# A change to a kernel

A Trainium2 kernel in raw Bass. Each change is traced through the code before it is run; then its result is given, and at the end why.

## The inputs

The reference program's inputs, by name, type and shape:

~~~text
L0_attn_a_x: float32 [2, 1024, 512]
L0_attn_a_w_in: float32 [2560, 512]
L0_attn_a_w_out: float32 [512, 512]
L0_attn_b_Wq1: float32 [512, 512]
L0_attn_b_Wq2: float32 [512, 512]
L0_attn_b_Wk: float32 [512, 512]
L0_attn_b_Wv: float32 [512, 512]
L0_attn_b_Wlam: float32 [512, 16]
L0_attn_b_Wo: float32 [512, 512]
L0_ffn_w_gate_up: float32 [4096, 512]
L0_ffn_w_proj: float32 [512, 2048]
~~~

## The kernel

This version passes the check below. Parts that the changes do not touch are left out, as marked.

~~~python
from contextlib import ExitStack
import concourse.bass as bass
from concourse import mybir
F32 = mybir.dt.float32
F32R = mybir.dt.float32r
BF16 = mybir.dt.bfloat16
F16 = mybir.dt.float16
ALU = mybir.AluOpType
ACT = mybir.ActivationFunctionType
AX = mybir.AxisListType
ds = bass.ds
P = 128
D = 512
NB, S = 2, 1024
NT = NB * S
BLK = 512
NBLK = NT // BLK
TPB = BLK // P
# ... lines 19 to 28 left out
UP = 1024.0
class Steps:
    def __init__(self, eng, sem, per=0, before=0, turn=0):
        self.eng, self.sem, self.per, self.before, self.turn, self.k = eng, sem, per, before, turn, 0
    def did(self, ins):
        ins.then_inc(self.sem, 1)
        self.k += 1
        return ins
    def value(self):
        return self.before + self.turn * self.per + self.k
    def settle(self):
        self.eng.wait_ge(self.sem, self.value())
NAMES = ("q", "k", "v", "a", "g")
COL = {n: i * D for i, n in enumerate(NAMES)}
NSTEP = NBLK * KT
NP = 3
PIECES = NSTEP * NP
DEPTH = 3
HPQ = TPB * (P // HD)
NORMS = [("in", 0, -9), ("in", 1, 0), ("in", 2, 1), ("mid", 0, 4), ("in", 3, 5), ("mid", 1, 8), ("mid", 2, 12),
         ("mid", 3, NSTEP)]
NORM_NTH = {(kind, blk): g for g, (kind, blk, _) in enumerate(NORMS)}
STATS_IN = {at: g for g, (_, _, at) in enumerate(NORMS)}
ROOT_IN = {at + 1: g for g, (_, _, at) in enumerate(NORMS)}
TURN_IN = {at + 2: g for g, (_, _, at) in enumerate(NORMS)}
OUT_IN = {KT * (i + 1): i for i in range(NBLK - 1)}
TURN_USES = []
for _s in range(-1, NSTEP):
    if _s in TURN_IN or _s == -1:
        _g = TURN_IN.get(_s, 0)
        TURN_USES += [("norm", _g, t) for t in range(TPB)]
    if _s in OUT_IN:
        TURN_USES += [("out", OUT_IN[_s], t) for t in range(TPB)]
def lows_by(g, t):
    return sum(TPB for n, (kind, _, _) in enumerate(NORMS) if kind == "mid" and n < g) + t + 1
class FeedForward:
    def __init__(self, nc, ctx, tag, core, gate_up, down, mem):
        sem = lambda n: ctx.enter_context(nc.semaphore(f"{tag}_{n}"))
        self.core, self.gu, self.wd, self.hT = core, gate_up, down, core["hT16"]
        self.h, self.hi, self.lo, self.sg, self.sq, self.acc, self.rinv = mem
        self.made_up, self.gated, self.hidden, self.squared, self.sq_added = (
            sem("made_up"), sem("gated"), sem("hidden"), sem("squared"), sem("sq_added"))
        self.summed, self.rooted, self.scaled, self.high, self.low = (
            sem("summed"), sem("rooted"), sem("scaled"), sem("high"), sem("low"))
        self.down, self.added, self.vec = sem("down"), sem("added"), sem("s_vec")
        self.halves_read = sem("halves_read")
# ... lines 75 to 93 stand in the diff
            between(m)
# ... lines 95 to 101 stand in the diff
            pe.wait_ge(self.low, j * MT + m + 1)
            if m == 0:
                if j == NBLK - 1:
                    pe.wait_ge(self.rooted, NBLK)
                    pe.wait_ge(self.hidden, NBLK * MT)
                elif j:
                    pe.wait_ge(self.added, j * TPB)
            for t in range(TPB):
                for half, src in enumerate((self.hi, self.lo)):
                    last = pe.matmul(self.down_bank(j, t), src[:, m * BLK + t * P:m * BLK + (t + 1) * P],
                                     self.wd[:, m * D:(m + 1) * D],
                                     start=(m + half == 0), stop=(m == MT - 1 and half == 1))
                if m == MT - 1:
# ... lines 115 to 121 stand in the diff
        n = i * MT + m
# ... lines 123 to 129 stand in the diff
        if n >= 2:
            act.wait_ge(self.sq_added, n - 1)
        act.activation(self.sq[m % 2], self.h[:, m * BLK:(m + 1) * BLK], ACT.Square).then_inc(self.squared, 1)
    def root(self, act, i):
# ... lines 134 to 140 stand in the diff
        if i and m < MT - 1:
            act.wait_ge(self.halves_read, (i - 1) * (MT - 1) + m + 1)
        elif i:
            act.wait_ge(self.down, i * TPB)
        act.activation(self.hi[:, m * BLK:(m + 1) * BLK], self.h[:, m * BLK:(m + 1) * BLK],
                       ACT.Copy).then_inc(self.high, 1)
    def gates(self, act, i, between=lambda m: None):
        for m in range(MT):
            self.gate(act, i, m)
            if m:
                self.square(act, i, m - 1)
            between(m)
        self.square(act, i, MT - 1)
    def add_square(self, dve, i, m):
        n = i * MT + m
        dve.wait_ge(self.squared, n + 1)
        if m == 0:
            if i:
                dve.wait_ge(self.summed, i)
            dve.tensor_copy(self.acc, self.sq[0]).then_inc(self.sq_added, 1)
        else:
            dve.wait_ge(self.sq_added, n)
# ... lines 163 to 169 stand in the diff
            self.hidden_unit(dve, i, m)
            if m:
                self.add_square(dve, i, m - 1)
            between(m)
        self.add_square(dve, i, MT - 1)
    def invert(self, dve, i):
        dve.wait_ge(self.rooted, i + 1)
        dve.reciprocal(self.rinv, self.rinv).then_inc(self.vec, 1)
        dve.wait_ge(self.vec, i + 1)
    def scale(self, dve, i, m):
        hm = self.h[:, m * BLK:(m + 1) * BLK]
        dve.tensor_tensor(hm, hm, self.rinv, ALU.mult).then_inc(self.scaled, 1)
    def low_half(self, dve, i, m):
        a, b = m * BLK, (m + 1) * BLK
        dve.wait_ge(self.high, i * MT + m + 1)
        dve.tensor_tensor(self.lo[:, a:b], self.h[:, a:b], self.hi[:, a:b], ALU.subtract).then_inc(self.low, 1)
    def halves(self, dve, i):
        self.invert(dve, i)
        for m in range(MT + 1):
            if m < MT:
                self.scale(dve, i, m)
            if m:
                self.low_half(dve, i, m - 1)
    def first_halves_and_second_block(self, dve, between=lambda m: None):
        self.invert(dve, 0)
        for m in range(MT + 1):
            if m < MT:
                self.scale(dve, 0, m)
            if m:
                self.low_half(dve, 0, m - 1)
                dve.wait_ge(self.low, m)
                self.hidden_unit(dve, 1, m - 1)
            if m > 1:
                self.add_square(dve, 1, m - 2)
            if m < MT:
                between(m)
        self.add_square(dve, 1, MT - 1)
    def add(self, dve, j, t):
        xt = self.core["x"][:, (j * TPB + t) * D:(j * TPB + t + 1) * D]
        dve.scalar_tensor_tensor(xt, self.down_bank(j, t), 1.0 / UP, xt, ALU.mult, ALU.add).then_inc(self.added, 1)
    def adds(self, dve, j):
        for t in range(TPB):
            dve.wait_ge(self.down, j * TPB + t + 1)
            self.add(dve, j, t)
LAST = NORM_NTH["mid", NBLK - 1]
FULL = {j: len(NORMS) + j for j in range(NBLK - 1)}
def phase_first(nc, core, x_in, w_inT, w_outT, w_guT, w_pT, wq1, wq2, wk):
    with ExitStack() as ctx:
        sem = lambda n: ctx.enter_context(nc.semaphore("a_" + n))
# ... lines 219 to 231 left out
        ff = FeedForward(nc, ctx, "f1", core, core["W"][:, 0:KT * 2 * HID], core["W"][:, KT * 2 * HID:], (
            win[:, 0:MT * BLK], parts[:, :].bitcast(F16), yo[:, :].bitcast(F16),
            [win[:, (MT + i) * BLK:(MT + i + 1) * BLK] for i in range(2)],
            [win[:, (MT + 2 + i) * BLK:(MT + 3 + i) * BLK] for i in range(2)], q_sb[:, :], qq[:, :]))
# ... lines 236 to 255 left out
        var_ready, root_ready, rows_ready, turned, kept, low_kept = (
            sem("var_ready"), sem("root_ready"), sem("rows_ready"), sem("turned"), sem("kept"), sem("low_kept"))
        vec, gp = sem("s_vec"), sem("s_gp")
        bank, x = core["banks"], core["x"]
# ... lines 260 to 262 left out
        def ring(s, j):
            return bank[(5 * s + j) % 4]
# ... lines 265 to 268 left out
        def turn_bank(g, t):
            at = 4 + t if g >= LAST else 6 + t % 2
            return bank[at].rearrange("p (k t) -> p k t", k=KT)
        def out_bank(i, t):
            return bank[4 + t if i == NBLK - 1 else 6 + t % 2]
# ... lines 274 to 309 left out
        def _(pe):
            def free(use):
                n = TURN_USES.index(use)
                before = [u for u in TURN_USES[:n] if u[2] % 2 == use[2] % 2]
                if before:
# ... lines 315 to 317 left out
                    elif NORMS[g][0] == "in":
                        pe.wait_ge(kept, g * TPB + t + 1)
                    else:
                        pe.wait_ge(low_kept, lows_by(g, t))
            def turn(g, t):
                if g < LAST:
                    free(("norm", g, t))
                elif g == LAST:
# ... lines 326 to 343 left out
            def project(s, j):
                i, c = divmod(s, KT)
                name = NAMES[j]
                if i == 0:
                    if c == 0:
                        pe.wait_ge(w_loaded[name], 16)
                    elif j == 0:
# ... lines 351 to 355 left out
                elif s:
                    if j == 0:
                        pe.wait_ge(dve_took, 2 * s - 1)
                    elif j == 1:
                        pe.wait_ge(act_took, 3 * s - 1)
                    elif j == 2:
# ... lines 362 to 370 left out
            def group(n):
# ... lines 372 to 374 left out
                pe.matmul(bank[5], core["groupones"][:, :], wabs[n % DEPTH], start=True,
                          stop=True).then_inc(group_summed, 1)
            def head_squares(s):
                pe.wait_ge(squared, s + 1)
                if s:
                    pe.wait_ge(q_scaled, s)
                for t in range(TPB):
                    heads = P // HD
                    last = pe.matmul(bank[4][:, t * heads:(t + 1) * heads], qq[:, t * P:(t + 1) * P],
                                     head_cols[:, :], start=True, stop=True)
                last.then_inc(sq_summed, 1)
            def spread(s):
                pe.wait_ge(spread_root, s + 1)
                for t in range(TPB):
                    last = pe.transpose(bank[4][:, t * P:(t + 1) * P], qq[:, t * P:(t + 1) * P], core["ident"][:, :])
                last.then_inc(spread_done, 1)
            pe.wait_ge(ident_ready, 1)
            for t in range(TPB):
                turn(0, t)
            pe.wait_ge(const_ready, 1)
            for s in range(NSTEP):
                project(s, 0)
                group(NP * s)
                project(s, 1)
                head_squares(s)
                project(s, 2)
                group(NP * s + 1)
                if s in OUT_IN:
                    for t in (0, 1):
                        output(OUT_IN[s], t)
                if s in TURN_IN:
                    for t in (0, 1):
                        turn(TURN_IN[s], t)
                project(s, 3)
                spread(s)
                if s in OUT_IN:
                    for t in (2, 3):
                        output(OUT_IN[s], t)
                if s in TURN_IN:
                    for t in (2, 3):
                        turn(TURN_IN[s], t)
                project(s, 4)
                group(NP * s + 2)
            def weights(m):
                if m < 2:
                    pe.wait_ge(dve_took, 2 * NSTEP - 1 + m)
                    pe.wait_ge(act_took, 3 * NSTEP - 1 + m)
                if m % 4 == 0:
                    pe.wait_ge(made, NP * (NSTEP - KT + 2 + m // 8) + m // 4 % 2 + 1)
            def gated_rest(m):
                if 3 <= m < 7:
# ... lines 426 to 431 stand in the diff
                        turn(FULL[j], (m - 7) // 2)
# ... lines 433 to 441 stand in the diff
            ff.up(pe, 2, between=turn_block(0))
            pe.wait_ge(kept, (FULL[0] + 1) * TPB)
            ff.finish(pe, 1, following=2)
            pe.wait_ge(low_kept, 4 * TPB)
            ff.up(pe, 3, between=turn_block(1))
            pe.wait_ge(kept, (FULL[1] + 1) * TPB)
            ff.finish(pe, 2, following=3)
            ff.finish(pe, 3, between=turn_block(2))
        @block.scalar
        def _(act):
            def load(n):
                s, j = divmod(n, NP)
                i, c = divmod(s, KT)
                if j < 2:
                    src = w_guT[i * P:(i + 1) * P, (2 * c + j) * D:(2 * c + j + 1) * D]
                else:
                    src = w_pT[(i * KT + c) * P:(i * KT + c + 1) * P, :]
                act.dma_start(stage[n % 2], src).then_inc(piece_loaded[n % 2], 16)
            def piece(n):
                act.wait_ge(piece_loaded[n % 2], 16 * (n // 2 + 1))
                if n >= DEPTH:
                    act.wait_ge(made, n - DEPTH + 1)
                act.activation(wabs[n % DEPTH], stage[n % 2], ACT.Abs).then_inc(w_abs, 1)
                act.activation(sign[n % DEPTH], stage[n % 2], ACT.Sign).then_inc(w_sign, 1)
                if n + 2 < PIECES:
                    act.wait_ge(w_sign, n + 1)
                    load(n + 2)
            def root(g):
                act.wait_ge(var_ready, g)
                act.activation(dev[g % 2][:, :], var[g % 2][:, :], ACT.Sqrt).then_inc(root_ready, 1)
            def keep(g, t):
                kind, blk = of(g)
                act.wait_ge(turned, g * TPB + t + 1)
                act.activation(half(blk, 0, t) if kind == "mid" else whole(blk, t), turn_bank(g, t),
                               ACT.Copy).then_inc(kept, 1)
            def first_root_of(t):
                act.wait_ge(first_var, t + 1)
                act.activation(dev[0][:, t:t + 1], var[0][:, t:t + 1], ACT.Sqrt).then_inc(first_root, 1)
            for t in range(2):
                first_root_of(t)
                load(t)
            keep(0, 0)
            for t in range(2, TPB):
                first_root_of(t)
                keep(0, t - 1)
            keep(0, TPB - 1)
            act.preload_act_table_set("sigmoid_and_others")
            act.wait_ge(const_ready, 1)
            for s in range(NSTEP):
# ... lines 491 to 510 left out
                act.activation(qq[:, :].rearrange("p (g d) -> p g d", d=HD),
                               inv_q[:, :].unsqueeze(2).to_broadcast([P, HPQ, HD]),
                               ACT.Sqrt).then_inc(spread_root, 1)
# ... lines 514 to 518 left out
                act.activation(ring(s, 3), ring(s, 3), ACT.Sigmoid, bias=core["two"][:, 0:1]).then_inc(sigmoided, 1)
# ... lines 520 to 534 left out
            def keep_block(j):
                def between(m):
# ... lines 537 to 540 left out
                return between
            ff.gates(act, 0, between=gated_rest)
# ... lines 543 to 550 left out
            for i in range(1, NBLK):
# ... lines 552 to 554 left out
                if i + 1 < NBLK:
                    ff.gates(act, i + 1, between=keep_block(i - 1))
# ... lines 557 to 560 left out
        def _(pool):
# ... lines 562 to 565 left out
            pool.memset(core["ones"][:, :], 1.0).then_inc(zeroed, 1)
# ... lines 567 to 585 left out
        def _(dve):
# ... lines 587 to 596 left out
            did(dve.memset(core["eps_up"][:, :], RMS_EPS / (UP * UP)))
# ... lines 598 to 600 left out
            def normal_stats(g):
# ... lines 602 to 611 left out
                did(dve.tensor_scalar(var[b][:, :], mv[b][:, 1:2 * TPB:2], LN_EPS,
                                      1.0 / (UP * UP) if kind == "mid" else 1.0, ALU.add, ALU.mult))
# ... lines 614 to 624 left out
            def keep_low(g, t):
                kind, blk = of(g)
                if kind == "mid":
                    dve.wait_ge(kept, g * TPB + t + 1)
                    dve.tensor_tensor(half(blk, 1, t), turn_bank(g, t), half(blk, 0, t),
                                      ALU.subtract).then_inc(low_kept, 1)
# ... lines 631 to 633 left out
            def quantise(n):
# ... lines 635 to 638 left out
                dve.tensor_scalar(sc[b], bank[5], 1.0 / GROUP, 1e-8, ALU.mult, ALU.max).then_inc(scaled, 1)
# ... lines 640 to 678 left out
            for s in range(NSTEP):
# ... lines 680 to 683 left out
                if g is not None:
# ... lines 685 to 687 left out
                did(dve.tensor_scalar(mean[:, :], bank[4][:, 0:HPQ], 1.0 / HD, RMS_EPS, ALU.mult, ALU.add))
# ... lines 689 to 692 left out
                if g is not None:
# ... lines 694 to 703 left out
                if g is not None:
# ... lines 705 to 717 left out
                dve.tensor_tensor(prefix[:, :], bank[4], q_sb[:, :], ALU.mult).then_inc(q_scaled, 1)
# ... lines 719 to 725 left out
                if g is not None:
# ... lines 727 to 742 left out
            def norm_block(j):
                def between(m):
# ... lines 745 to 750 left out
                return between
            ff.hidden_units(dve, 0, between=gated_rest)
            ff.first_halves_and_second_block(dve)
            for i in range(1, NBLK):
                ff.halves(dve, i)
                ff.adds(dve, i - 1)
                if i + 1 < NBLK:
                    ff.hidden_units(dve, i + 1, between=norm_block(i - 1))
# ... lines 759 to 762 left out
CQ = S // BLK
QT = S // P
HPT = P // HD
# ... lines 766 to 791 left out
    kind, n, last = name[:-1], int(name[-1]), r == TURNS - 1
# ... lines 793 to 810 left out
EPILOGUE = [("den", UNITS - 1, 1)]
EPILOGUE_BANKS = [7]
PLACES = [(u, i, place) for u in range(UNITS) for i in range(NS) for place in range(2)]
PART_AT, ENDING, STEADY = {}, {}, []
for _n, _at in enumerate(PLACES):
    _job = job_from(*_at)
    if _job:
        STEADY.append(_job)
        _parts = PARTS.get(_job[0], 1)
        for _part in range(_parts):
            assert PLACES[_n + _part] not in PART_AT, (_job, PLACES[_n + _part])
            PART_AT[PLACES[_n + _part]] = (_job, _part)
        ENDING[PLACES[_n + _parts - 1]] = _job
JOBS = PROLOGUE + STEADY + EPILOGUE
JOB_BANK = PROLOGUE_BANKS + [7] * len(STEADY) + EPILOGUE_BANKS
NTH = {job: n for n, job in enumerate(JOBS)}
assert len(NTH) == len(JOBS) == len(JOB_BANK)
ON_DVE = [job[0] in ("norm", "neg") for job in JOBS]
FREED_BY_DVE = [sum(ON_DVE[:n + 1]) for n in range(len(JOBS))]
FREED_BY_ACT = [n + 1 - FREED_BY_DVE[n] for n in range(len(JOBS))]
LAST_ON_BANK = [max([m for m in range(n) if JOB_BANK[m] == JOB_BANK[n]], default=None) for n in range(len(JOBS))]
def row_in(u, i):
    n = u * NS + i + LEAD
    return divmod(n, NR) if n < UNITS * NR else None
def out_in(u, i):
    r, w = divmod(u, 2)
    return (r - 1 + w, OUT_AT[w][i]) if i in OUT_AT[w] and 0 < r + w < TURNS else None
OUTS = [(r, two) for r in range(TURNS - 1) for two in range(QT // 2)]
PAIR_USES = [("row", *divmod(n, NR), a) for n in range(LEAD) for a in range(2)]
for _u in range(UNITS):
    for _i in range(NS):
        PAIR_USES += [("score", _u, _i, a) for a in range(2)]
        if row_in(_u, _i):
            PAIR_USES += [("row", *row_in(_u, _i), a) for a in range(2)]
        if out_in(_u, _i):
            PAIR_USES.append(("out", *out_in(_u, _i), 0))
PAIR_NTH = {use: n for n, use in enumerate(PAIR_USES)}
def summed_by(u, s):
    return sum(1 for t in range(NS) if STEPS[t][1]) * u + sum(1 for t in range(s + 1) if STEPS[t][1])
EARLIER_SUMS = summed_by(UNITS - 2, NS - 1)
def first_weights(sp, core, wq1, wq2, wk):
    by_rows = lambda w: w.rearrange("(k p) n -> p k n", p=P)[:, :, 0:P]
    own = lambda i: core["lent"][:, i * BLK:(i + 1) * BLK].rearrange("p (k n) -> p k n", k=KT)
    sp.dma_start(own(0), by_rows(wk)).then_inc(core["lent_loaded"][0], 16)
    for w, src in enumerate((wq1, wq2)):
        for j in range(HPT):
# ... lines 857 to 863 stand in the diff
        sem = lambda n: ctx.enter_context(nc.semaphore("b_" + n))
        sb = lambda n, w, dt=F32: ctx.enter_context(nc.sbuf_tensor("b_" + n, [P, w], dt))
        lent, lent_loaded = core["lent"], core["lent_loaded"]
        early, middle, down = sb("early", 8 * S), sb("middle", 8 * S), sb("down", 4 * S)
        totals, probs, rest = sb("totals", 2 * HPT * BLK), sb("probs", 2 * HPT * BLK), sb("rest", 3 * BLK)
        kT = [[early[:, w * S:(w + 1) * S], middle[:, w * S:(w + 1) * S]] for w in range(2)]
        qT = [[early[:, (2 + w) * S:(3 + w) * S], middle[:, (2 + w) * S:(3 + w) * S]] for w in range(2)]
        v_rows = [early[:, 4 * S:6 * S], middle[:, 4 * S:6 * S]]
        wv_all, spare = early[:, 6 * S:8 * S], [middle[:, 6 * S + i * BLK:6 * S + (i + 1) * BLK] for i in range(4)]
        wk_sl = [lent[:, 0:BLK], spare[0]]
        wq_sl = [[lent[:, (1 + w) * BLK:(2 + w) * BLK], spare[1 + w]] for w in range(2)]
        last_bias = sb("last_bias", BLK)
        bias = [spare[3].bitcast(BF16), last_bias[:, :].bitcast(BF16)]
        yT = [down[:, 0:S], sb("yT1", S)[:, :]]
        lamT = down[:, S:2 * S]
        y_part = [down[:, 2 * S + i * BLK:2 * S + (i + 1) * BLK] for i in range(2)]
        rden = [down[:, 3 * S + i * BLK:3 * S + (i + 1) * BLK] for i in range(2)]
        total = [totals[:, i * HPT * BLK:(i + 1) * HPT * BLK] for i in range(2)]
        prob = [probs[:, i * HPT * BLK:(i + 1) * HPT * BLK] for i in range(2)]
        wo_sl = [sb(f"wo{i}", D) for i in range(2)]
        lam_all = sb("lam_all", KT * HEADS)
        gu, wd = early[:, :].bitcast(BF16), down[:, :].bitcast(BF16)
        ff = FeedForward(nc, ctx, "f2", core, gu, wd, (
            middle[:, :], totals[:, :].bitcast(F16), probs[:, :].bitcast(F16),
            [lent[:, 0:BLK], lent[:, BLK:2 * BLK]], [lent[:, 2 * BLK:3 * BLK], rest[:, 0:BLK]],
            rest[:, BLK:2 * BLK], rest[:, 2 * BLK:3 * BLK]))
        ones_b, select = sb("ones_b", P, BF16), sb("select", QT)
        maxima = [sb(f"maxima{i}", HPT * QT * CQ) for i in range(2)]
        rounded, neg2, negT = sb("rounded", P, BF16), sb("neg2", P), sb("negT", P, BF16)
        after_part = sb("after_part", 2)
        ident_b, later_key, mask = sb("ident_b", P, BF16), sb("later_key", P, BF16), sb("mask", P)
        lam_dram = nc.dram_tensor("lam_rows", [HEADS, NT], F32).ap()
        wk_loaded, wo_loaded = [lent_loaded[0], sem("wk_loaded1")], [sem(f"wo_loaded{i}") for i in range(2)]
        wq_loaded = [[lent_loaded[1 + w], sem(f"wq_loaded{w}1")] for w in range(2)]
        late_added, late_var, late_root, late_ready = (
            sem("late_added"), sem("late_var"), sem("late_root"), sem("late_ready"))
        wv_loaded, lam_loaded = sem("wv_loaded"), sem("lam_loaded")
        lam_kept, lamT_loaded = sem("lam_kept"), sem("lamT_loaded")
        filled, fill_copied, fill_added = sem("filled"), sem("fill_copied"), sem("fill_added")
        row_done, row_max, neg_ready, bias_ready = (
            sem("row_done"), sem("row_max"), sem("neg_ready"), sem("bias_ready"))
        scored, exped, weighed, summed = sem("scored"), sem("exped"), sem("weighed"), sem("summed")
        y_copied, y_ready, inverted, taken = sem("y_copied"), sem("y_ready"), sem("inverted"), sem("taken")
        out_done, out_added = sem("out_done"), sem("out_added")
        shared = sem("shared")
        turn_ready, high_kept = sem("turn_ready"), sem("high_kept")
# ... lines 910 to 924 left out
        bank, x, hT = core["banks"], core["x"], core["hT"]
# ... lines 926 to 932 left out
        def turn_bank(t):
            return bank[TPB + t].rearrange("p (k t) -> p k t", k=KT)
# ... lines 935 to 948 left out
        def _(sp):
# ... lines 950 to 996 left out
            for q in range(4):
                for part in range(2):
                    cols = slice(part * HID + q * D, part * HID + (q + 1) * D)
# ... lines 1000 to 1009 left out
        def _(pe):
            def free(n):
                m = LAST_ON_BANK[n]
                if m is not None:
# ... lines 1014 to 1017 left out
            def project(weights, r, c, k, to):
                at = ((r // HT * CQ + c) * KT + k) * BLK
                return pe.matmul(to, weights[:, k * P:(k + 1) * P], hT[:, at:at + BLK],
                                 start=(k == 0), stop=(k == KT - 1))
            def fill(job, part):
                n, kind = NTH[job], job[0]
                to = bank[JOB_BANK[n]]
                if part == 0:
                    free(n)
                if kind == "k":
                    _, r, c = job
                    if part == 0:
                        pe.wait_ge(wk_loaded[r % 2], 16 * (r // 2 + 1))
                    last = project(wk_sl[r % 2], r, c, part, to)
                elif kind == "q":
                    _, r, w, c = job
                    if part == 0:
                        pe.wait_ge(wq_loaded[w][r % 2], 16 * HPT * (r // 2 + 1))
                    last = project(wq_sl[w][r % 2], r, c, part, to)
                elif kind == "late":
# ... lines 1038 to 1041 left out
                elif kind == "lam":
# ... lines 1043 to 1049 left out
                elif kind == "v":
# ... lines 1051 to 1053 left out
                    t = 2 * two + part // 2
                    for k in (part % 2 * 2, part % 2 * 2 + 1):
# ... lines 1056 to 1059 left out
                elif kind == "den":
                    _, u, c = job
                    pe.wait_ge(summed, summed_by(u, CHUNK_LAST[c]))
                    if u == UNITS - 1:
                        pe.wait_ge(shared, summed_by(u, CHUNK_LAST[c]) - EARLIER_SUMS)
                    for j in range(HPT):
                        rows = slice(HEAD_AT[j] * HD, (HEAD_AT[j] + 1) * HD)
                        last = pe.matmul(to[rows, :], core["ones"][:, 0:HD], heads(total[(u * CQ + c) % 2])[:, j],
                                         start=True, stop=True)
                elif kind == "neg":
# ... lines 1070 to 1077 left out
                if part == PARTS.get(kind, 1) - 1:
                    last.then_inc(filled, 1)
            def fill_all(job):
                for part in range(PARTS.get(job[0], 1)):
                    fill(job, part)
            def take_pair(use):
                n = PAIR_NTH[use]
                if n >= 3:
# ... lines 1086 to 1088 left out
                    elif kind == "out":
# ... lines 1090 to 1124 left out
            def scores(u, s):
# ... lines 1126 to 1137 left out
                for a in range(2):
                    if not diagonal:
                        to.append(take_pair(("score", u, s, a)))
                    for j in (2 * a, 2 * a + 1):
                        rows = slice(j * HD, (j + 1) * HD)
                        pe.matmul(to[a][:, j % 2, off:BLK], ones_b[rows, :],
                                  bias[u % 2][rows, c * BLK + off:(c + 1) * BLK],
# ... lines 1145 to 1150 left out
            def weigh(u, s):
# ... lines 1152 to 1159 left out
                for j in range(HPT):
                    pe.wait_ge(exped, (u * NS + s) * 2 + j // 2 + 1)
                    at = kt * 2 * P + r % 2 * P + (w * 2 + j % 2) * HD
                    last = pe.matmul(bank[6][HEAD_AT[j] * HD:(HEAD_AT[j] + 1) * HD, off:BLK],
# ... lines 1164 to 1176 left out
                    scores(u, i)
                    if u * NS + i:
                        weigh(*divmod(u * NS + i - 1, NS))
                    if i in FILL_BEFORE_ROWS and (u, i, 0) in PART_AT:
                        fill(*PART_AT[u, i, 0])
                    if row_in(u, i):
                        row(*row_in(u, i))
                    if i not in FILL_BEFORE_ROWS and (u, i, 0) in PART_AT:
                        fill(*PART_AT[u, i, 0])
                    if (u, i, 1) in PART_AT:
                        fill(*PART_AT[u, i, 1])
                    if out_in(u, i):
                        output(*out_in(u, i))
            weigh(UNITS - 1, NS - 1)
            def weights(m):
                if m == 0:
                    pe.wait_ge(exped, 2 * NS * UNITS)
                if m % 4 == 0:
                    pe.wait_ge(quarter_loaded[m // 4], 32)
            def tail_output(t):
                if t == 0:
                    pe.wait_ge(wo_loaded[(TURNS - 1) % 2], 16 * ((TURNS - 1) // 2 + 1))
                    pe.wait_ge(y_copied, UNITS * CQ)
                    pe.wait_ge(fill_copied, FREED_BY_ACT[-1])
                    pe.wait_ge(fill_added, FREED_BY_DVE[-1])
                pe.wait_ge(y_ready, CQ * UNITS - 1 + t // TPB)
                if t >= TPB:
                    pe.wait_ge(tail_added, t - TPB + 1)
                pe.matmul(bank[TPB + t % TPB], yT[(TURNS - 1) % 2][:, t * P:(t + 1) * P],
                          wo_sl[(TURNS - 1) % 2][:, :], start=True, stop=True).then_inc(tail_done, 1)
            def tail_turn(blk, t):
                if blk == 1:
                    pe.wait_ge(tail_added, TPB + t + 1)
                elif blk == 2:
                    pe.wait_ge(tail_low, t + 1)
                else:
                    pe.wait_ge(ff.added, t + 1)
                pe.wait_ge(tail_rows, (blk - 1) * TPB + t + 1)
                for k in range(KT):
                    last = pe.transpose(turn_bank(t)[:, k], tail_row(t)[:, k * P:(k + 1) * P], core["ident"][:, :])
                last.then_inc(tail_turned, 1)
            def between(i):
                def hook(m):
                    if i == 0 and m == 0:
                        for job in EPILOGUE:
# ... lines 1222 to 1232 stand in the diff
            pe.wait_ge(down_loaded, 16)
            ff.finish(pe, 0, following=1)
            ff.up(pe, 2, between=between(2))
            pe.wait_ge(tail_low, 3 * TPB)
            ff.finish(pe, 1, following=2)
            ff.up(pe, 3)
            ff.finish(pe, 2, following=3)
            ff.finish(pe, 3)
        @block.scalar
        def _(act):
            def copy_out(job):
                n, kind = NTH[job], job[0]
                src = bank[JOB_BANK[n]]
                if ON_DVE[n]:
                    if kind == "norm":
                        act.wait_ge(filled, n + 1)
                        act.activation(halved(job[1], 0, job[2]), src.rearrange("p (k t) -> p k t", k=KT),
                                       ACT.Copy).then_inc(high_kept, 1)
                    return
                act.wait_ge(filled, n + 1)
                if kind == "k":
                    _, r, c = job
                    half, cols = P // 2, slice(c * BLK, (c + 1) * BLK)
                    for w in range(2):
                        own = slice(w * half, (w + 1) * half)
                        other = slice((1 - w) * half, (2 - w) * half)
                        act.activation(kT[w][r % 2][own, cols], src[own, :], ACT.Copy)
                        last = act.activation(kT[w][r % 2][other, cols], src[own, :], ACT.Copy)
                elif kind == "q":
                    _, r, w, c = job
                    last = act.activation(qT[w][r % 2][:, c * BLK:(c + 1) * BLK], src, ACT.Copy)
                elif kind == "late":
                    at = (NBLK - 1) * KT * BLK
                    last = act.activation(
                        hT[:, at:at + KT * BLK].rearrange("p (k t) -> p k t", k=KT)[:, :, job[1] * P:(job[1] + 1) * P],
                        src.rearrange("p (k t) -> p k t", k=KT), ACT.Copy)
                elif kind == "lam":
                    for j in range(NBLK):
                        own = slice(j * HD, j * HD + HEADS)
                        last = act.activation(yT[0][own, 0:BLK], src[own, :], ACT.Sigmoid)
                elif kind == "v":
                    _, pair, part = job
                    last = act.activation(v_rows[pair % 2][:, part * 4 * P:(part + 1) * 4 * P], src, ACT.Copy)
                elif kind == "den":
                    _, u, c = job
# ... lines 1278 to 1282 left out
            def weigh_out(u, c):
# ... lines 1284 to 1287 left out
                act.activation(y_part[k % 2][:, :], bank[6][:, :], ACT.Copy).then_inc(y_copied, 1)
            def exps(u, s):
# ... lines 1290 to 1294 left out
                elif summed_by(u, s) > 2:
                    act.wait_ge(summed, summed_by(u, s) - 2)
# ... lines 1297 to 1299 left out
                for a in range(2):
                    act.wait_ge(scored, 2 * g + a + 1)
                    act.activation(held(u, s)[:, 2 * a:2 * a + 2, off:BLK], pair_banks(("score", u, s, a))[:, :, off:BLK],
                                   ACT.Exp, scale=SCALE).then_inc(exped, 1)
            copy_out(PROLOGUE[0])
            act.wait_ge(late_var, 1)
            act.activation(l_root[:, :], l_var[:, :], ACT.Sqrt).then_inc(late_root, 1)
            for job in PROLOGUE[1:]:
                copy_out(job)
            for u in range(UNITS):
                for i in range(NS):
# ... lines 1311 to 1315 left out
                    if u == UNITS - 2 and i == 0:
                        act.wait_ge(early_var, 1)
                        act.activation(e_root[:, :], e_var[:, :], ACT.Sqrt).then_inc(early_root, 1)
# ... lines 1319 to 1322 left out
            def between(i):
                def hook(m):
# ... lines 1325 to 1327 left out
                    if i == 0 and m == 14:
                        act.wait_ge(tail_var, 1)
                        act.activation(t_root[:, :], t_var[:, :], ACT.Sqrt).then_inc(tail_root, 1)
                    if m - 1 in TURN_AT.get(i, {}):
                        blk, t = TURN_AT[i][m - 1]
# ... lines 1333 to 1335 left out
            ff.gates(act, 0, between=between(0))
            ff.root(act, 0)
            for m in range(MT):
# ... lines 1339 to 1342 left out
                between(1)(m)
            ff.square(act, 1, MT - 1)
            for i in range(1, NBLK):
# ... lines 1346 to 1348 left out
                if i + 1 < NBLK:
                    ff.gates(act, i + 1, between=between(i + 1))
        @block.gpsimd
        def _(pool):
# ... lines 1353 to 1356 left out
            def spread(u):
                pool.wait_ge(fill_added, FREED_BY_DVE[NTH[("neg", u)]])
                for c in range(CQ):
                    pool.tensor_tensor(
                        bias[u % 2][:, c * BLK:(c + 1) * BLK].rearrange("p (t q) -> p t q", t=TPB),
# ... lines 1362 to 1364 left out
            def add_up(u, s):
# ... lines 1366 to 1370 left out
                if n > 1:
                    pool.wait_ge(summed, n - 1)
                own = slice(0, 2 if u == UNITS - 1 else HPT)
                acc = heads(total[(u * CQ + c) % 2])[:, own, off:BLK]
                pool.tensor_tensor(acc, acc, held(u, s)[:, own, off:BLK], ALU.add).then_inc(summed, 1)
            def take(u, c):
                k, (r, w) = u * CQ + c, divmod(u, 2)
                part, yc = y_part[k % 2][:, :], yT[r % 2][:, c * BLK:(c + 1) * BLK]
# ... lines 1379 to 1382 left out
                if not w:
                    if r >= 2:
                        pool.wait_ge(out_added, OUTS.index((r - 1, 0)))
                    pool.tensor_tensor(yc, part, rden[k % 2][:, :], ALU.mult).then_inc(y_ready, 1)
                else:
# ... lines 1388 to 1390 left out
                    pool.tensor_tensor(part, part, rden[k % 2][:, :], ALU.mult).then_inc(taken, 1)
                    pool.wait_ge(taken, m + 1)
                    pool.tensor_tensor(part, part, lamT[:, c * BLK:(c + 1) * BLK], ALU.mult).then_inc(taken, 1)
                    pool.wait_ge(taken, m + 2)
                    pool.wait_ge(y_ready, k - 1)
                    pool.tensor_tensor(yc, yc, part, ALU.subtract).then_inc(y_ready, 1)
# ... lines 1397 to 1408 left out
        def _(dve):
# ... lines 1410 to 1436 left out
            def share_sum(u, s):
# ... lines 1438 to 1444 left out
                acc = heads(total[(u * CQ + c) % 2])[:, 2:HPT, off:BLK]
                dve.tensor_tensor(acc, acc, held(u, s)[:, 2:HPT, off:BLK], ALU.add).then_inc(shared, 1)
# ... lines 1447 to 1456 left out
            def split(job):
                n, u = NTH[job], job[1]
                src = bank[JOB_BANK[n]][:, 0:P]
                dve.wait_ge(filled, n + 1)
                for part in range(2):
                    v.did(dve.tensor_copy(rounded[:, :], src))
                    v.settle()
                    v.did(dve.scalar_tensor_tensor(src, rounded[:, :], after_part[:, part:part + 1], src,
# ... lines 1465 to 1469 left out
            def finish(job):
# ... lines 1471 to 1474 left out
                src = bank[JOB_BANK[n]]
# ... lines 1476 to 1495 left out
            def early_stats(part):
                if part == 0:
                    dve.wait_ge(out_added, OUTS.index((HT, 0)))
                for t in (2 * part, 2 * part + 1):
                    v.did(dve.bn_stats(e_stats[:, 6 * t:6 * t + 6], x[:, t * D:(t + 1) * D]))
                if part == QT // 2 - 1:
# ... lines 1502 to 1505 left out
                    v.did(dve.tensor_scalar(e_var[:, :], e_mv[:, 1:2 * QT:2], LN_EPS, 1.0 / (UP * UP),
# ... lines 1507 to 1519 left out
            for t in range(TPB):
                xt = x[:, (NT // P - TPB + t) * D:(NT // P - TPB + t + 1) * D]
                dve.scalar_tensor_tensor(xt, bank[t], 1.0 / UP, xt, ALU.mult, ALU.add).then_inc(late_added, 1)
# ... lines 1523 to 1552 left out
                    for place in range(2):
                        if (u, i, place) in ENDING and ON_DVE[NTH[ENDING[u, i, place]]]:
                            finish(ENDING[u, i, place])
                    if out_in(u, i):
                        add_out(*out_in(u, i))
                    if i in INVERT_AT:
                        c, half = INVERT_AT[i]
                        if u >= c:
                            invert(u - c, c, half)
                    if u == UNITS - 3 and i < QT // 2:
                        early_stats(i)
                    if u == UNITS - 1 and STEPS[i][1]:
                        share_sum(u, i)
            dve.wait_ge(out_added, len(OUTS))
            def x_tile(n):
                return x[:, n * D:(n + 1) * D]
            def tail_add(t):
                dve.wait_ge(tail_done, t + 1)
                dve.tensor_tensor(x_tile(QT + t), x_tile(QT + t), bank[TPB + t % TPB], ALU.add).then_inc(tail_added, 1)
            def tail_stats():
                dve.wait_ge(tail_added, QT)
                for t in range(QT):
                    v.did(dve.bn_stats(t_stats[:, 6 * t:6 * t + 6], x_tile(QT + t)))
                v.settle()
                for t in range(QT):
                    v.did(dve.bn_aggr(t_mv[:, 2 * t:2 * t + 2], t_stats[:, 6 * t:6 * t + 6]))
                v.settle()
                dve.tensor_scalar(t_var[:, :], t_mv[:, 1:2 * QT:2], LN_EPS, 1.0 / (UP * UP),
                                  ALU.add, ALU.mult).then_inc(tail_var, 1)
            def tail_norm(blk):
                if blk > 1:
                    dve.wait_ge(tail_turned, (blk - 1) * TPB)
                if blk == 2:
                    dve.wait_ge(tail_root, 1)
                    v.did(dve.reciprocal(t_inv[:, :], t_root[:, :]))
                    v.settle()
                for t in range(TPB):
                    n = blk * TPB + t
                    mv, inv = (e_mv, e_inv) if blk < 2 else (t_mv, t_inv)
                    at = n % QT
                    dve.tensor_scalar(tail_row(t), x_tile(n), mv[:, 2 * at:2 * at + 1], inv[:, at:at + 1],
                                      ALU.subtract, ALU.mult).then_inc(tail_rows, 1)
            def between(i):
                def hook(m):
                    if i == 0 and m == 0:
                        for part in range(2):
# ... lines 1599 to 1605 stand in the diff
                    if m - 1 in TURN_AT.get(i, {}):
                        blk, t = TURN_AT[i][m - 1]
                        dve.wait_ge(tail_high, (blk - 1) * TPB + t + 1)
                        dve.tensor_tensor(halved(blk, 1, t), turn_bank(t), halved(blk, 0, t),
                                          ALU.subtract).then_inc(tail_low, 1)
                return hook
            ff.hidden_units(dve, 0, between=between(0))
            ff.first_halves_and_second_block(dve, between=between(1))
            for i in range(1, NBLK):
                ff.halves(dve, i)
                ff.adds(dve, i - 1)
                if i + 1 < NBLK:
                    ff.hidden_units(dve, i + 1, between=between(i + 1))
            ff.adds(dve, NBLK - 1)
def build(nc, x, w_inT, w_outT, wq1, wq2, wk, wv, wlam, wo, w_guT, w_pT, out):
    nc.disable_value_cache = True
    with ExitStack() as ctx:
        sb = lambda n, w, dt=F32: ctx.enter_context(nc.sbuf_tensor(n, [P, w], dt))
        core = {
            "x": sb("x", NT // P * D), "hT": sb("hT", KT * NT),
            "ident": sb("ident", P), "ones": sb("ones", P),
            "groupones": sb("groupones", P, BF16),
            "two": sb("two", 1), "eps_up": sb("eps_up", 1),
        }
        core["hT16"] = core["hT"][:, :].bitcast(F16)
        core["psum"] = ctx.enter_context(nc.psum_tensor("psum", [P, 8 * BLK], F32))
        core["banks"] = [core["psum"][:, i * BLK:(i + 1) * BLK] for i in range(8)]
        core["norm_banks"] = core["banks"][6:8]
        wide = [P, KT * 2 * HID + MT * D]
        core["W_dram"] = nc.dram_tensor("ternary", wide, BF16).ap()
        lent_width = 3 * BLK
        core["lent"] = sb("lent", lent_width)[:, :]
        core["lent_loaded"] = [ctx.enter_context(nc.semaphore(f"lent_loaded{i}")) for i in range(3)]
        with nc.sbuf_tensor("W", wide, BF16) as core["W"]:
            phase_first(nc, core, x, w_inT, w_outT, w_guT, w_pT, wq1, wq2, wk)
        phase_rest(nc, core, wq1, wq2, wk, wv, wlam, wo, out)
def layout(inputs):
    import numpy as _np
    a = {n: _np.asarray(v) for n, v in inputs.items()}
    turn = lambda w: _np.ascontiguousarray(w.T)
    by_turn = lambda w: _np.ascontiguousarray(
        w.reshape(D, 2, HT, P // 2).transpose(0, 2, 1, 3).reshape(D, D))
    return {
        "in_x": _np.ascontiguousarray(a["L0_attn_a_x"].reshape(NT, D)),
        "in_w_inT": turn(a["L0_attn_a_w_in"]), "in_w_outT": turn(a["L0_attn_a_w_out"]),
        "in_wq1": a["L0_attn_b_Wq1"], "in_wq2": a["L0_attn_b_Wq2"], "in_wk": by_turn(a["L0_attn_b_Wk"]),
# ... lines 1652 to 1667 left out
~~~

## The check

Each version is built for the chip and then run in the instruction-level simulator with its race detector on. The run must end, and the outputs must be finite and agree with the reference within bounds. A version can fail by a data race, a semaphore race, a deadlock, NaN or inf, wrong values, a read of memory that it has not written, or a refusal by the build. The simulator fills memory that was never written with NaN and refuses most reads of bytes that still belong to an earlier tile. The race detector takes semaphore waits and drains, with what follows from them, as order. Queue order serves between TensorE's matmuls and transposes, except in the row-tile case below; on another engine it does not order a compute instruction's write after an earlier compute instruction's read, whatever the distance. It also counts as data races, when nothing orders them, two engines on one PSUM bank and 32-partition quadrant, reads included; two matmuls from different row tiles of one tiling mode into one bank and quadrant; and two Pool instructions in which different Q7 cores both read or both write the same 16 partitions, the cores being counted from each operand's start partition. A wait on an engine's compute instruction covers its earlier compute instructions. Most reads of SBUF or PSUM bytes last written under another tensor's name are refused, padding included.

## Change 1, to the kernel above

~~~diff
--- before.py
+++ after.py
@@ -75,19 +75,27 @@
         self.bank = core["banks"]
     def down_bank(self, j, t):
         return self.bank[t if j == NBLK - 1 else TPB + t]
+    def up_bank(self, i, m):
+        return m * 2 if i == 1 and m < 4 else m % 2 * 2
+    def sum_bank(self, i):
+        return self.bank[2 if i else 6]
     def up(self, pe, i, weights=lambda m: None, between=lambda m: None):
         for m in range(MT):
             n = i * MT + m
             weights(m)
-            if n >= 2:
+            if i == 1 and m in (4, 5):
+                pe.wait_ge(self.hidden, n - 3)
+            elif n >= 2 and not (i == 1 and m in (2, 3)):
                 pe.wait_ge(self.hidden, n - 1)
-            if m == 1 and i:
+            if i == 1 and m == 3:
+                pe.wait_ge(self.rooted, 1)
+            if i > 1 and m == 1:
                 pe.wait_ge(self.rooted, i)
             for part, col in enumerate((m * P, HID + m * P)):
                 for k in range(KT):
                     for half in range(2):
                         at = ((i * 2 + half) * KT + k) * BLK
-                        last = pe.matmul(self.bank[m % 2 * 2 + part],
+                        last = pe.matmul(self.bank[self.up_bank(i, m) + part],
                                          self.gu[:, k * 2 * HID + col:k * 2 * HID + col + P], self.hT[:, at:at + BLK],
                                          start=(k + half == 0), stop=(k == KT - 1 and half == 1))
             last.then_inc(self.made_up, 1)
@@ -95,7 +103,7 @@
     def sum_squares(self, pe, i):
         pe.wait_ge(self.sq_added, i * MT + MT)
         pe.wait_ge(self.hidden, i * MT + MT)
-        pe.matmul(self.bank[2], self.core["ones"][:, :], self.acc, start=True, stop=True).then_inc(self.summed, 1)
+        pe.matmul(self.sum_bank(i), self.core["ones"][:, :], self.acc, start=True, stop=True).then_inc(self.summed, 1)
     def finish(self, pe, j, following=None, between=lambda m: None):
         for m in range(MT):
             pe.wait_ge(self.high, j * MT + m + 1)
@@ -115,7 +123,7 @@
                     last.then_inc(self.down, 1)
             if m < MT - 1:
                 last.then_inc(self.halves_read, 1)
-            if m == 1 and following is not None:
+            if m == (1 if j else 2) and following is not None:
                 self.sum_squares(pe, following)
             between(m)
     def gate(self, act, i, m):
@@ -123,7 +131,7 @@
         act.wait_ge(self.made_up, n + 1)
         if n >= 2:
             act.wait_ge(self.hidden, n - 1)
-        act.activation(self.sg[m % 2], self.bank[m % 2 * 2], ACT.Silu, scale=1.0 / UP).then_inc(self.gated, 1)
+        act.activation(self.sg[m % 2], self.bank[self.up_bank(i, m)], ACT.Silu, scale=1.0 / UP).then_inc(self.gated, 1)
     def square(self, act, i, m):
         n = i * MT + m
         act.wait_ge(self.hidden, n + 1)
@@ -134,7 +142,7 @@
         act.wait_ge(self.summed, i + 1)
         if i:
             act.wait_ge(self.scaled, i * MT)
-        act.activation(self.rinv, self.bank[2], ACT.Sqrt, bias=self.core["eps_up"][:, 0:1],
+        act.activation(self.rinv, self.sum_bank(i), ACT.Sqrt, bias=self.core["eps_up"][:, 0:1],
                        scale=1.0 / (HID * UP * UP)).then_inc(self.rooted, 1)
     def high_half(self, act, i, m):
         act.wait_ge(self.scaled, i * MT + m + 1)
@@ -163,7 +171,7 @@
             dve.tensor_tensor(self.acc, self.acc, self.sq[m % 2], ALU.add).then_inc(self.sq_added, 1)
     def hidden_unit(self, dve, i, m):
         dve.wait_ge(self.gated, i * MT + m + 1)
-        dve.scalar_tensor_tensor(self.h[:, m * BLK:(m + 1) * BLK], self.bank[m % 2 * 2 + 1], 1.0 / UP,
+        dve.scalar_tensor_tensor(self.h[:, m * BLK:(m + 1) * BLK], self.bank[self.up_bank(i, m) + 1], 1.0 / UP,
                                  self.sg[m % 2], ALU.mult, ALU.mult).then_inc(self.hidden, 1)
     def hidden_units(self, dve, i, between=lambda m: None):
         for m in range(MT):
@@ -426,6 +434,12 @@
                     output(NBLK - 1, m - 3)
                 if 10 <= m < 14:
                     turn(LAST, m - 10)
+            def last_turns_read(m):
+                if m == 0:
+                    pe.wait_ge(low_kept, 4 * TPB)
+            def first_sum(m):
+                if m == 0:
+                    ff.sum_squares(pe, 0)
             def turn_block(j):
                 def between(m):
                     if m in (7, 9, 11, 13):
@@ -433,9 +447,8 @@
                 return between
             pe.wait_ge(low_kept, TPB)
             ff.up(pe, 0, weights=weights, between=gated_rest)
-            ff.sum_squares(pe, 0)
             pe.wait_ge(low_kept, 2 * TPB)
-            ff.up(pe, 1)
+            ff.up(pe, 1, weights=last_turns_read, between=first_sum)
             pe.wait_ge(made, PIECES)
             ff.finish(pe, 0, following=1)
             pe.wait_ge(low_kept, 3 * TPB)
@@ -857,7 +870,7 @@
             sp.dma_start(own(1 + w)[:, :, j * HD:(j + 1) * HD],
                          by_rows(src)[:, :, HEAD_AT[j] * HD:(HEAD_AT[j] + 1) * HD]
                          ).then_inc(core["lent_loaded"][1 + w], 16)
-TURN_AT = {0: {11 + t: (1, t) for t in range(TPB)}, 1: {3 + 2 * t: (2, t) for t in range(TPB)},
+TURN_AT = {0: {11 + t: (1, t) for t in range(TPB)}, 1: {6 + 2 * t: (2, t) for t in range(TPB)},
            2: {7 + 2 * t: (3, t) for t in range(TPB)}}
 def phase_rest(nc, core, wq1, wq2, wk, wv, wlam, wo, out):
     with ExitStack() as ctx:
@@ -1222,11 +1235,12 @@
                             fill_all(job)
                     if i == 0 and 3 <= m < 3 + QT:
                         tail_output(m - 3)
+                    if i == 1 and m == 0:
+                        ff.sum_squares(pe, 0)
                     if m in TURN_AT.get(i, {}):
                         tail_turn(*TURN_AT[i][m])
                 return hook
             ff.up(pe, 0, weights=weights, between=between(0))
-            ff.sum_squares(pe, 0)
             pe.wait_ge(tail_low, TPB)
             ff.up(pe, 1, between=between(1))
             pe.wait_ge(tail_low, 2 * TPB)
@@ -1599,7 +1613,7 @@
                             invert(UNITS - 1, 1, part)
                     if i == 0 and 4 <= m < 4 + QT:
                         tail_add(m - 4)
-                    if (i, m) in ((0, 8), (1, 0), (2, 1)):
+                    if (i, m) in ((0, 8), (1, 2), (2, 1)):
                         tail_norm(i + 1)
                     if (i, m) == (0, 12):
                         tail_stats()
~~~

### Trace

1. Hunks in order.
 - `up_bank`/`sum_bank`: block 1, m=0..3 takes bank pairs 0/1, 2/3, 4/5, 6/7; other units alternate 0/1 and 2/3. The block 0 sum goes to bank 6, the others stay in bank 2.
 - `up`: waits on `hidden` and `rooted` re-cut for i=1.
 - `sum_squares`, `gate`, `root`, `hidden_unit`: follow the new banks.
 - `finish`: `sum_squares(following)` moves to m=2 for j=0.
 - Phase one: `sum_squares(0)` moves behind unit (1,0), and `low_kept >= 4*TPB` is taken at (1,0).
 - `TURN_AT[1]` becomes 6, 8, 10, 12.
 - Phase two: `sum_squares(0)` moves into hook (1,0).
 - `tail_norm(2)` moves from hook (1,0) to (1,2).

 The code shows HID as four quarters of D=512, so MT=16; TPB=4, NBLK=4.

2. Are banks 0..3 free for block 1? n=16+m.
 - m=0: waits `hidden >= 15`. Bank 0/1 was last read by unit (0,14), the 15th.
 - m=1: waits `hidden >= 16`, unit (0,15). The old `rooted` wait there guarded the sum in bank 2, which is now in bank 6.
 - m=4: n=20 waits `hidden, n - 3` = 17, unit (1,0), the last user of 0/1.
 - m=5: waits 18, unit (1,1), the last user of 2/3.
 - m=6: waits 21, unit (1,4). m=15: n=31 waits 30, unit (1,13).

 The gate's read on ACT comes before each of these, because `hidden_unit` waits for `gated`. All counts match the previous user of the pair.

3. Units (1,2) and (1,3) have no `hidden` wait. Who last touched banks 4..7 in phase one? `turn(LAST, m - 10)` puts transposes in `bank[4+t]` at m=10..13 of block 0. ACT `keep` reads them, and DVE `keep_low` waits `kept` before reading and raising `low_kept`. Mid norms give 4 each, so LAST ends at `lows_by(7,3)` = 3*4+4 = 16, which is `low_kept >= 4*TPB`, taken by `last_turns_read` at m=0. Earlier DVE reads of bank 5 and the out banks lie before that increment, and a wait on an engine's compute instruction covers its earlier compute instructions. Closed for 4, 5, 6 and 7.

4. Can that wait of 16 hang, since `sum_squares(0)` now comes after it? The bodies of DVE and ACT `gated_rest` are left out. The printed order helps: DVE runs `ff.hidden_units(dve, 0, between=gated_rest)` and then directly `ff.first_halves_and_second_block(dve)` without a hook, whose `invert` needs `rooted`. The old `finish(0)` overwrote banks 4..7 after that, so the LAST reads belong to `gated_rest`, ahead of the final `add_square(0,15)`. The old sum needed `sq_added >= 16`, so it already needed those reads, and therefore ACT's `keep`, to be done before the root. Nothing there depends on the moved sum. No cycle.

5. The block 0 sum in bank 6. Writer: `sum_squares(0)` after unit (1,0), with `sq_added >= 16` and `hidden >= 16`. Reader: `root(0)`, which waits `summed >= 1` and reads `self.sum_bank(i)` = bank 6, then raises `rooted` to 1. Next writer: unit (1,3), banks 6/7, behind `pe.wait_ge(self.rooted, 1)`. `acc` is not overwritten early: `add_square(1,0)` waits `summed >= 1`.
 Does PE stall in a ring at m=3? `rooted` 1 needs ACT's gates(0) and squares, and the sum already issued at m=0. DVE `invert(0)` waits `rooted` and only then frees unit (1,0); PE needs `hidden` 17 first at m=4. The chain runs one way.

6. Later sums. `sum_squares(1)` at m=2 of `finish(0)` writes bank 2 after `hidden >= 32`, so unit (1,15) has been read. It needs `sq_added` 32, which DVE reaches at the end of `first_halves_and_second_block` with no input from `finish(0)`. The `high`/`low` counts of 3 at m=2 come from that same DVE pass and ACT. `up(2)` at m=1 waits `rooted >= 2`, after root(1) read bank 2. For i=3 it waits 3. Moving the sum one step later blocks nobody: `high_half(1,0)` needs `halves_read` 1, raised at m=0.

7. `finish(0)` writes `down_bank(0,t)` = banks 4..7, now also used by units (1,2) and (1,3), that is `hidden` 19 and 20. PE has passed `hidden >= 30` at (1,15) by then. Ordered by that wait.

8. Phase two, banks 4..7 before block 1. `tail_output` uses 4+t%4, and `tail_turn(1,t)` follows it after `tail_added >= TPB+t+1`. DVE reads the turns after `tail_high`, raising `tail_low`. PE waits `tail_low >= TPB` before `up(1)`, and hook (1,0) writes bank 6 after it. Old accumulator and fill reads of banks 6 and 7 are covered by `y_copied`, `fill_copied` and `fill_added` at t=0.

9. `tail_turn(2,t)` now at m=6,8,10,12 into banks 4,5,6,7, which units (1,2) and (1,3) used. Is one turn too early? The t=0 hook follows unit (1,6), which waited `hidden >= 21`; units (1,2) and (1,3) are 19 and 20. Both ACT's gate reads and DVE's reads are before that. The old positions 3 and 5 would have been unsafe; 6 is not. `finish(0)` waits `tail_low >= 8` before overwriting these banks.

10. Can the hooks hang? `tail_turn(2,0)` needs `tail_rows >= 5`. DVE writes those rows at hook (1,2), after `hidden_unit(1,1)`, so it needs only up(1,1) and `high` 2. Its own waits are `tail_turned >= 4` (block 0) and `tail_root` (ACT at (0,14)). ACT and DVE take the turn at hook m=7: ACT may need `made_up` 24, `scaled` 8 and `hidden` 23; DVE gives scale(0,7) and hidden_unit(1,6) before its hook, and PE reaches (1,7) on `hidden >= 22`. The middle turn, m=8, goes at hook 9. The last, m=12, goes at hook 13, below 16, so all four are taken. `tail_norm(3)` at (2,1) waits `tail_turned` 8, raised inside `up(1)`.

11. The body of `tail_row` and ACT's loop at lines 1339-1342 are left out. The rows' writer is still behind `tail_turned >= 4` and their reader behind `tail_rows`; only the span is shifted.

12. Operand legality: `up_bank`+1 is at most 7, every matmul writes one bank of 512 fp32, and each accumulation group has its bank to itself. The Trainium skill's PSUM page says a first matmul clears written-bits over its whole bank; units and the sum never have groups open together in a bank.

13. Weighing: no fault follows from printed lines. The riskiest new access is unit (1,3) overwriting the sum in bank 6, closed by `pe.wait_ge(self.rooted, 1)`; next is `tail_turn(2,0)` over bank 4, closed by the `hidden >= 21` wait of (1,6). The remaining doubt lies in the omitted hook bodies. The forecast is that the version passes.

Verdict before the run: it passes the check (chance of passing: 88 in 100).

### Result

The version passed the check. It also gave the right result on a Trainium2 chip.

## Why change 1 passed

A near version failed with a data race:

~~~text
PsumBankConflict: PSUM bank conflict (core 0): PE WRITE(psum) and the earlier Activation READ(psum) both use PSUM bank 4, partitions 0-31, and nothing orders them: the earlier instruction is Activation instruction #1128 and engine PE is only synchronized with Activation instructions through #1127.
Prior Instruction I-16703 : ACT Activation wait:S[f2_hidden]>=17 out=[dt.float32@lent_set:[[1536, 128], [1, 512]]] in=[dt.float32@psum_set+2048:[[4096, 128], [1, 512]], 0, 0.0009765625, 0] func=ActivationFunctionType.Silu  update:S[f2_gated]++1
[cut]
~~~

From that version to this one:

~~~diff
--- before.py
+++ after.py
@@ -871,5 +871,5 @@
                          by_rows(src)[:, :, HEAD_AT[j] * HD:(HEAD_AT[j] + 1) * HD]
                          ).then_inc(core["lent_loaded"][1 + w], 16)
-TURN_AT = {0: {11 + t: (1, t) for t in range(TPB)}, 1: {5 + 2 * t: (2, t) for t in range(TPB)},
+TURN_AT = {0: {11 + t: (1, t) for t in range(TPB)}, 1: {6 + 2 * t: (2, t) for t in range(TPB)},
            2: {7 + 2 * t: (3, t) for t in range(TPB)}}
 def phase_rest(nc, core, wq1, wq2, wk, wv, wlam, wo, out):
~~~

It could most easily have broken where the block 2 turns reuse banks 4 to 7, which the change also gives to units (1,2) and (1,3). `m * 2 if i == 1 and m < 4` puts the gate input of (1,2) in bank 4. The line that keeps it right is `1: {6 + 2 * t: (2, t) for t in range(TPB)}`. The turn into bank 4 then follows unit (1,6), n=22, whose `pe.wait_ge(self.hidden, n - 1)` asks for 21. Unit (1,2) is `hidden` 19, and its `hidden_unit` waits on `gated`, so ACT's read is done.

The near version had `5 + 2 * t`. Its first turn followed unit (1,5), which waits for `n - 3` = 18, that is only through (1,1). The `tail_rows` wait adds nothing: `tail_norm(2)` runs after `hidden_unit(1,1)`, also 18. The message shows the Silu gate with `f2_hidden>=17` reading at `psum_set+2048`, 2048/512 = bank 4: the gate of (1,2). It does not print the PE instruction, likely a transpose of `tail_turn(2,0)`.

The deciding rule, from the message and the check, is that PE and ACT on one bank and quadrant need an order. The Trainium skill's PSUM page says such a collision is a hardware error. The near version on a chip: not run.

The trace in hindsight. The forecast was right. Step 9 decided it: units (1,2) and (1,3) are `hidden` 19 and 20, and the turn's 21 covers both. One statement is false. Step 10: "needs only up(1,1) and `high` 2". Before hook (1,2) DVE also runs `add_square(1,0)`, which waits for `squared` 17 and `summed` 1. Both come ahead of the turn: the sum is issued at hook (1,0). Steps 4, 10 and 11 rest partly on left-out hook and loop bodies; the pass settles their doubts for the simulator, and the chip run gave the right result.

To carry over. When some units of a loop move to other PSUM banks and their waits are re-cut, recount for every later user of those banks which unit the preceding semaphore wait really covers. Here one hook earlier left it at 18 instead of the needed 19.
